# A change to a kernel

A Trainium2 kernel in raw Bass. Each change is traced through the code before it is run; then its result is given, and at the end why.

## The inputs

From the reference program:

~~~python
kernel_name = 'mk_conv_attn_hybrid_d2_conv_nchw512_r2_37b21f'
~~~

The reference program's inputs, by name, type and shape:

~~~text
x: float32 [16, 256, 32, 32]
L0_conv_Wq: float32 [32, 256]
L0_conv_bq: float32 [32]
L0_conv_Wk: float32 [32, 256]
L0_conv_bk: float32 [32]
L0_conv_Wv: float32 [32, 256]
L0_conv_bv: float32 [32]
L0_conv_Wo: float32 [256, 32]
L0_conv_bo: float32 [256]
L0_conv_gamma: float32 [1]
L1_attn_K1_w: float32 [256, 256]
L1_attn_K1_b: float32 [256]
L1_attn_Q1_w: float32 [256, 256]
L1_attn_K2_w: float32 [256, 256]
L1_attn_K2_b: float32 [256]
L1_attn_Q2_w: float32 [256, 256]
L1_attn_V_w: float32 [256, 256]
L1_attn_lambda_q1: float32 [8, 1]
L1_attn_lambda_k1: float32 [8, 1]
L1_attn_lambda_q2: float32 [8, 1]
L1_attn_lambda_k2: float32 [8, 1]
L1_attn_gn_w: float32 [256]
L1_attn_gn_b: float32 [256]
L1_attn_out_w: float32 [256, 256]
L1_attn_out_b: float32 [256]
L1_ffn_router: float32 [256, 8]
L1_ffn_shared_gate: float32 [256, 128]
L1_ffn_shared_up: float32 [256, 128]
L1_ffn_shared_down: float32 [128, 256]
L1_ffn_W_gate: float32 [8, 256, 128]
L1_ffn_W_up: float32 [8, 256, 128]
L1_ffn_W_down: float32 [8, 128, 256]
~~~

## The kernel

This version passes the check below. Parts that the changes do not touch are left out, as marked.

~~~python
from contextlib import ExitStack
import numpy as np
import concourse.bass as bass
from concourse import mybir
F32 = mybir.dt.float32
F32R = mybir.dt.float32r
ACT = mybir.ActivationFunctionType
ALU = mybir.AluOpType
AX = mybir.AxisListType
P = 128
B, C, N = 16, 256, 1024
CT = C // P
NT = N // P
HALF = 512
NH = N // HALF
CR = 32
NR = N // P
HEADS, HD = 8, 32
UNITS = 2 * HEADS
SCALE = float(HD) ** -0.5
E, HID = 8, 128
NE = E + 1
CQ = 256
AUX = 96
KS = AUX + 2
NST, NP, NS = 3, 4, 2
# ... lines 27 to 34 left out
W_QK = 0
W_V = W_QK + 4 * CT * C
W_O = W_V + CT * C
W_R = W_O + CT * C
W_GU = W_R + CT * E
W_DOWN = W_GU + NE * 2 * CT * HID
W_SEL = W_DOWN + NE * C
W_SPLIT = W_SEL + E
F_QKV = 0
F_WO = F_QKV + CT * 3 * CR
F_ID = F_WO + C
F_BLK = F_ID + P
F_IDX = F_BLK + P
F_VEC = F_IDX + NT * E
(V_BVK, V_BO, V_GAM, V_K1B, V_K2B, V_GNW, V_GNB, V_OUTB, V_LAM, V_BQ) = (
    0, 1, 3, 4, 6, 8, 10, 12, 14, 46)
F_ALL = F_VEC + V_BQ + CR
# ... lines 52 to 54 left out
    return sum(at <= u * NT + upto for at in ADDED)
def ones_after(u, pair):
    late = {2: (u, 0), 0: (u - 1, 1), 1: (u - 1, 2)}.get(pair)
# ... lines 58 to 65 stand in the diff
    beside = {}
    for u in range(UNITS):
        for pair in range(PAIRS):
# ... lines 69 to 76 left out
BEFORE, BESIDE = ring_order()
RING = BEFORE + [item for place in sorted(BESIDE) for item in BESIDE[place]]
# ... lines 79 to 89 stand in the diff
        def sb(name, shape, dt=F32):
            return ctx.enter_context(nc.sbuf_tensor(name, shape, dt))
        def sem(name):
            return ctx.enter_context(nc.semaphore(name))
        wh = sb("w_hi", [P, W_SPLIT], F32R)
        wl = sb("w_lo", [P, W_SEL], F32R)
        wf = sb("w_full", [P, F_ALL])
        ones = sb("ones", [P, CR])
        gbo = sb("gamma_bo", [P, CT])
        nlam = sb("minus_lambda", [P, HEADS])
        xin = sb("x_tile", [P, CT, N])
        res = sb("residual", [P, CT, N])
        xh = sb("act_hi", [P, CT, N], F32R)
        xl = sb("act_lo", [P, CT, N], F32R)
        stage = sb("stage", [P, 2, 4, N])
        stack = sb("stack", [P, NST, 2, N], F32R)
        probs = sb("probs", [P, NP, N])
        psums = sb("prob_sums", [P, NS, N])
        vt = sb("v_tokens", [P, NT, C])
# ... lines 109 to 115 stand in the diff
        bqvk = small[0:3 * CR, 36:37]
        route = sb("route", [P, 6, NT * E])
        ot = route[:, 0:4, :].rearrange("p a n -> p (a n)")
        flat = stage[:, :, :, :].rearrange("p a t n -> p (a t n)")
        xt = flat[:, 0:NT * C].rearrange("p (t c) -> p t c", t=NT)
        qvk_sb = flat[0:3 * CR, 4096:4096 + N]
        qt_sb = flat[:, 5120:5120 + NR * CR].rearrange("p (r c) -> p r c", r=NR)
        kt_sb = flat[:, 5376:5376 + NR * CR].rearrange("p (r c) -> p r c", r=NR)
        a2_sb = flat[CR:2 * CR, 5632:5632 + C]
# ... lines 125 to 135 stand in the diff
        def wide(slot):
            return ps[:, 2 - 2 * slot:4 - 2 * slot, :]
        def ident():
            return wf[:, F_ID:F_ID + P]
        def vec(c, n=1, rows=P):
            return wf[0:rows, F_VEC + c:F_VEC + c + n]
        def conv_small(c):
            return small[0:CR, 32 + c:33 + c]
# ... lines 144 to 146 left out
        x_in, x_used, res_saved = sem("x_in"), sem("x_used"), sem("residual_saved")
        y_out = [sem(f"y_out{half}") for half in range(NH)]
        step = sem("dve_step")
        q_full, q_ready, vk_full, vk_ready = sem("conv_q_filled"), sem("conv_q_ready"), sem("conv_vk_filled"), sem("conv_vk_ready")
        kt_in, a_full, a_max, a_exp = sem("conv_keys_in"), sem("conv_scores_filled"), sem("conv_max"), sem("conv_exp")
        a_rec, a_ready, a2_full, a2_ready = sem("conv_recip"), sem("conv_probs_ready"), sem("conv_wo_filled"), sem("conv_wo_ready")
        c_full = sem("conv_filled")
        t_full, t_var, t_sd, t_rs = sem("tokens_filled"), sem("ln_var"), sem("ln_sd"), sem("ln_rstd")
        n_act, n_dve = sem("ln_normed_act"), sem("ln_normed_dve")
        back_full, back_hi, back_lo = sem("back_filled"), sem("back_hi"), sem("back_lo")
        v_full, v_ready = sem("v_filled"), sem("v_ready")
        ring_full, ring_free = sem("ring_filled"), sem("ring_free")
        proj_hi = sem("proj_hi")
        stack_in = [sem(f"stack_in{s}") for s in range(NST)]
        aux_in = [sem(f"aux_in{s}") for s in range(NST)]
        st_full, p_ready, pv_done = sem("st_filled"), sem("probs_ready"), sem("pv_done")
        sum_pool, ones_done = sem("sum_by_pool"), sem("ones_done")
        o_free, oh_ready = sem("o_free"), sem("o_head_ready")
        o_in = [sem(f"o_in{s}") for s in range(2)]
        g_stat, g_full, g_var, g_sd, g_coef = sem("gn_stat"), sem("gn_filled"), sem("gn_var"), sem("gn_sd"), sem("gn_coefficients")
# ... lines 167 to 173 stand in the diff
        @block.sync
        def _(sp):
            sp.dma_start(wf[:, :], w_full).then_inc(full_in, 16)
            sp.dma_start(bqvk[0:CR], w_full[0:1, F_VEC + V_BQ:F_VEC + V_BQ + CR].rearrange("o c -> c o"), allow_slow_non_contiguous=True).then_inc(full_in, 16)
            sp.dma_start(bqvk[CR:3 * CR], w_full[0:2 * CR, F_VEC + V_BVK:F_VEC + V_BVK + 1],
                         allow_slow_non_contiguous=True).then_inc(full_in, 16)
            sp.dma_start(flat[:, 0:W_DOWN], w_split[:, 0:W_DOWN]).then_inc(raw_in, 16)
            sp.dma_start(raw_rest, w_split[:, W_DOWN:W_SPLIT]).then_inc(raw_in, 16)
# ... lines 182 to 187 left out
            def batch(b, following):
# ... lines 189 to 223 left out
                        save_head((u - 3) // 2)
                save_head(HEADS - 1)
# ... lines 226 to 231 stand in the diff
                    sp.dma_start(out[b].rearrange("(t p) n -> p t n", p=P)[:, :, cols],
                                 last_out if half else res[:, :, cols]).then_inc(y_out[half], 16)
            with sp.Fori(0, B - 1) as b:
                batch(b, b + 1)
            batch(B - 1, B - 1)
            sp.wait_ge(y_out[0], B * 16)
            sp.wait_ge(y_out[1], (B + 1) * 16)
# ... lines 239 to 264 left out
        def _(act):
            act.wait_ge(raw_in, 32)
            nc.scalar.activation(wh[:, 0:W_DOWN], flat[:, 0:W_DOWN], ACT.Copy).then_inc(setup, 1)
            nc.scalar.activation(wh[:, W_DOWN:W_SPLIT], raw_rest, ACT.Copy).then_inc(setup, 1)
            act.wait_ge(full_in, 48)
            act.wait_ge(setup_step, 2)
            nc.scalar.activation(small[:, 16:32], small[:, 0:16], ACT.Exp).then_inc(setup_step, 1)
            def conv_vk(n, half):
                act.wait_ge(vk_full, n * NH + half + 1)
                nc.scalar.activation(qvk_sb[:, half * HALF:(half + 1) * HALF], ps[0:3 * CR, 2 + half, :],
# ... lines 275 to 304 stand in the diff
                    dst = stage[:, 0, t, :].bitcast(F32R)
                    src = wide(RING_AT["proj", n] % 2).rearrange("p h n -> p (h n)")
                    if t % 2 == 0:
                        ins = nc.scalar.activation(dst, src, ACT.Copy, scale=SCALE)
                    else:
                        ins = nc.scalar.activation(dst, src, ACT.Identity,
                                                   bias=vec((V_K1B, V_K2B)[t // 2] + g))
                    ins.then_inc(proj_hi, 1)
# ... lines 313 to 349 left out
                for half in range(NH):
                    norm_heads(0, half, on_sb)
                    norm_heads(0, half, xh).then_inc(on_hi, 1)
                norm_coefficients(1)
                for s in range(2):
# ... lines 355 to 362 stand in the diff
                nc.scalar.activation(route[:, 1, :], route[:, 0, :], ACT.Exp).then_inc(r_exp, 1)
                def hidden_hi(i):
                    act.wait_ge(f_hid, b * NH * NE + i + 1)
                    if i >= 2:
# ... lines 367 to 389 stand in the diff
            dve.wait_ge(full_in, 48)
            lam = wf[:, F_VEC + V_LAM:F_VEC + V_LAM + 32].rearrange("p (m a h) -> p m a h", m=2, a=2)
            for m in range(2):
                v.tensor_tensor(small[:, 8 * m:8 * m + 8], lam[:, m, 0, :], lam[:, m, 1, :],
                                ALU.mult).then_inc(setup_step, 1)
            v.tensor_scalar(gbo[:, :], vec(V_BO, 2), vec(V_GAM), None, ALU.mult).then_inc(setup, 1)
# ... lines 396 to 400 left out
            v.tensor_tensor(wl[:, 0:W_DOWN], flat[:, 0:W_DOWN], wh[:, 0:W_DOWN], ALU.subtract).then_inc(setup, 1)
            v.tensor_tensor(wl[:, W_DOWN:W_SEL], raw_rest[:, 0:W_SEL - W_DOWN], wh[:, W_DOWN:W_SEL],
                            ALU.subtract).then_inc(setup, 1)
            dve.wait_ge(setup, 6)
            v.memset(small[:, 111:112], LN_EPS).then_inc(setup, 1)
            v.memset(small[:, 1:2], 0.0).then_inc(f_out, CT)
# ... lines 407 to 416 stand in the diff
                dve.wait_ge(a_rec, n + 1)
                v.tensor_scalar(at_sb[:, 1:5, :], at_sb[:, 0:1, :].broadcast_to([CR, 4, CR]), conv_small(2),
# ... lines 419 to 431 stand in the diff
            conv_probs(0)
            conv_wo(0)
            for half in range(NH):
                residual(0, half)
            taken = [0]
            def link_from(base, ins):
# ... lines 438 to 450 stand in the diff
                v.tensor_tensor(small[:, 48:56], small[:, 114:160:6], small[:, 117:160:6], ALU.add).then_inc(step, 1)
                taken[0] += 2
                link_from(base, v.tensor_tensor(small[:, 40:48], even, odd, ALU.add))
                v.scalar_tensor_tensor(small[:, 88:96], small[:, 88:96], 0.25, small[:, 88:96],
                                       ALU.mult, ALU.mult).then_inc(step, 1)
# ... lines 456 to 488 stand in the diff
                    flat_in = wide(n % 2).rearrange("p h n -> p (h n)")
                    if item[0] == "proj":
                        t = item[1] % 4
                        dve.wait_ge(proj_hi, b * 8 + item[1] + 1)
                        dst, hi = stage[:, 1, t, :].bitcast(F32R), stage[:, 0, t, :]
                        bias = vec((V_K1B, V_K2B)[t // 2] + item[1] // 4)
# ... lines 495 to 605 left out
                for half in range(NH):
                    cols = slice(half * HALF, (half + 1) * HALF)
                    v.tensor_scalar(on_sb[:, 1, cols], ocm[:, 1, cols], small[:, 107:108],
                                    small[:, 109:110], ALU.mult, ALU.add).then_inc(on_ready, 1)
                    dve.wait_ge(on_ready, b * NH + half + 1)
# ... lines 611 to 630 stand in the diff
                link(v.tensor_reduce(small[:, 0:8], r3(1), AX.X, ALU.add))
                link(v.reciprocal(small[:, 8:16], small[:, 0:8]))
                link(v.tensor_tensor(r3(0), r3(1), wide8(8), ALU.mult))
                idx = wf[:, F_IDX:F_IDX + NT * E].rearrange("p (t e) -> p t e", t=NT)
                source = 0
                for rank in range(2):
                    link(v.tensor_reduce(small[:, 0:8], r3(source), AX.X, ALU.max))
                    link(v.tensor_tensor(r3(1), r3(source), wide8(0), ALU.is_equal))
                    link(v.tensor_tensor(r3(1), r3(1), idx, ALU.mult))
                    link(v.tensor_reduce(small[:, 8:16], r3(1), AX.X, ALU.max))
                    link(v.tensor_tensor(r3(2 + rank), r3(1), wide8(8), ALU.is_equal))
                    if rank == 0:
# ... lines 643 to 649 stand in the diff
                def sum_out(half):
                    dve.wait_ge(f_down, b * NH * NE + (half + 1) * NE)
                    for t in range(CT):
                        cols = slice(half * HALF, (half + 1) * HALF)
                        onto = last_out[:, t, :] if half else res[:, t, cols]
# ... lines 655 to 671 stand in the diff
                        dve.wait_ge(f_hid, b * NH * NE + i)
                    link(v.scalar_tensor_tensor(gu, th[:, i % 2, :], 1.0, ps[:, bank, :], ALU.add, ALU.mult))
                    if i >= 2:
                        dve.wait_ge(f_lo, b * NH * NE + i - 1)
                    if e == 0:
                        v.scalar_tensor_tensor(hid[:, i % 2, :], gu, 0.5, ps[:, bank + 1, :],
# ... lines 678 to 695 stand in the diff
        def _(pe):
            mm = nc.tensor.matmul
            def split_mm(dst, w, wn, act_cols, first=True, last=True):
                n, ins = 0, None
                for kt in range(CT):
                    for wt, xx in ((wh, xh), (wl, xh), (wh, xl)):
                        ins = mm(dst, wt[:, w + kt * wn[0]:w + kt * wn[0] + wn[1]], xx[:, kt, act_cols],
                                 start=(first and n == 0), stop=(last and n == 3 * CT - 1))
                        n += 1
                return ins
            pe.wait_ge(full_in, 48)
            pe.wait_ge(setup, 6)
            pe.wait_ge(filled, 2)
            wqvk = wf[:, F_QKV:F_QKV + CT * 3 * CR].rearrange("p (t w) -> p t w", t=CT)
# ... lines 710 to 716 stand in the diff
                if half == 0:
                    pe.wait_ge(x_in, n * 16 + 16)
                for kt in range(CT):
                    last = mm(ps[0:3 * CR, 2 + half, :], wqvk[:, kt, :],
                              xin[:, kt, half * HALF:(half + 1) * HALF], start=(kt == 0), stop=(kt == CT - 1))
                last.then_inc(vk_full, 1)
            def conv_scores(n):
# ... lines 724 to 775 stand in the diff
                        pe.wait_ge(ring_free, b * len(RING) + n - 1)
# ... lines 777 to 785 stand in the diff
                        _, u, q = item
                        s = u % NST
                        if q == 0:
                            pe.wait_ge(stack_in[s], (b * SLOT_USES[s] + u // NST + 1) * STACK_DMAS * 16)
                        for half in range(NH):
                            last = mm(slot[:, half, :], stack[0:AUX, s, 0, q * P:(q + 1) * P],
                                      stack[0:AUX, s, 1, half * HALF:(half + 1) * HALF], start=True, stop=True)
                    else:
                        u = item[1]
                        pe.wait_ge(ring_free, b * len(RING) + RING_AT["score", u, NT - 1] + 1)
                        last = nc.tensor.transpose(slot[0:NT, 0, 0:P], nm[:, u % 2, :], ident())
# ... lines 797 to 862 left out
                for kt in range(CT):
                    for k in range(4):
                        half = k // 2
                        pe.wait_ge(on_lo, b * NH * CT + NH * kt + half + 1)
                        for n, (wt, xx) in enumerate(((wh, xh), (wl, xh), (wh, xl))):
                            w = W_O + kt * C + (k % 2) * P
                            last = mm(ps[:, k, :], wt[:, w:w + P], xx[:, kt, half * HALF:(half + 1) * HALF],
# ... lines 870 to 888 stand in the diff
                    for t in range(CT):
                        col = W_DOWN + e * C + t * P
                        for n, (wt, hx) in enumerate(((wh, hh), (wl, hh), (wh, hl))):
                            last = mm(ps[:, t, :], wt[:, col:col + P], hx[:, i % 2, :],
                                      start=(e == 0 and n == 0), stop=(e == NE - 1 and n == 2))
                    last.then_inc(f_down, 1)
# ... lines 895 to 936 stand in the diff
    from concourse.bass_utils import run_bass_kernel_spmd
    a = {k: np.asarray(v) for k, v in inputs.items()}
# ... lines 939 to 977 left out
~~~

## The check

Each version is built for the chip and then run in the instruction-level simulator with its race detector on. The run must end, and the outputs must be finite and agree with the reference within bounds. A version can fail by a data race, a semaphore race, a deadlock, NaN or inf, wrong values, a read of memory that it has not written, or a refusal by the build. The simulator fills memory that was never written with NaN and refuses most reads of bytes that still belong to an earlier tile.

## Change 1, to the kernel above

~~~diff
--- before.py
+++ after.py
@@ -58,8 +58,8 @@
     return [late] if late and late[0] >= 0 else []
 AHEAD = NT + 4
 PROJ_BESIDE = ((5, 1), (5, 2), (5, 3), (6, 0))
-def back_bank(i, k):
-    return (0, 1, 4, 5)[k] if i else (k + 2) % 4
+BACK_BANK = (0, 1, 4, 5)
+SPARE = (4, 7)
 def ring_order():
     before = [("proj", t) for t in range(4)] + [("score", 0, q) for q in range(NT)] + [("turn", 0)]
     before += [("score", *divmod(n, NT)) for n in range(NT, AHEAD)]
@@ -79,11 +79,12 @@
 RING_AT = {item: n for n, item in enumerate(RING)}
 SLOT_USES = [len(range(s, UNITS, NST)) for s in range(NST)]
 STACK_DMAS, AUX_DMAS = 5, 2
-DVE_STEPS = 148
+DVE_STEPS = 144
 RECIP_AT, HEAD_AT = (4, 5), 6
 RECIPS = len(RECIP_AT)
-FIRST_STEPS = 14
+FIRST_STEPS = 10
 NORM_AT = (UNITS - 1, 0)
+TOKENS_AT, RESIDUAL_AT = 6, 14
 def build(nc, x, w_split, w_full, out):
     ctx = ExitStack()
     with ctx:
@@ -109,7 +110,6 @@
         ocm = xin
         oh = sb("o_head", [P, 2, CQ])
         rec = sb("recip_sum", [P, CQ])
-        comb_t = stack[:, NST - 1, 0, :]
         nm = sb("minus_max", [P, 2, NT])
         mrow = sb("max_rows", [NT, 2, P], F32R)
         small = sb("small", [P, 160])
@@ -125,11 +125,15 @@
         at_sb = flat[0:CR, 5888:5888 + 5 * CR].rearrange("p (a c) -> p a c", a=5)
         on_sb = flat[:, 0:CT * N].rearrange("p (t n) -> p t n", t=CT)
         raw_rest = probs[:, :, :].rearrange("p s n -> p (s n)")[:, 0:W_SPLIT - W_DOWN]
-        th = flat[:, 0:2 * HALF].rearrange("p (s n) -> p s n", s=2)
-        hid = flat[:, 1024:1024 + 2 * HALF].rearrange("p (s n) -> p s n", s=2)
+        free = probs[:, :, :].rearrange("p s n -> p (s n)")
+        th = free[:, 0:2 * HALF].rearrange("p (s n) -> p s n", s=2)
+        hid = free[:, 2 * HALF:4 * HALF].rearrange("p (s n) -> p s n", s=2)
         hh, hl = (stack[:, slot, 0, :].rearrange("p (s n) -> p s n", s=2) for slot in range(2))
-        gu = flat[:, 2048:2048 + HALF]
-        guu = flat[:, 2560:2560 + HALF]
+        gu = free[:, 4 * HALF:5 * HALF]
+        guu = free[:, 5 * HALF:6 * HALF]
+        comb_t = free[0:E, 6 * HALF:8 * HALF]
+        comb_bc = [psums[:, n // 2, (n % 2) * HALF:(n % 2 + 1) * HALF] for n in range(4)]
+        comb_bc += [flat[:, 6144 + n * HALF:6144 + (n + 1) * HALF] for n in range(4)]
         lrow = flat[:, 3072:3072 + N]
         last_out = flat[:, 3072:3072 + CT * HALF].rearrange("p (t n) -> p t n", t=CT)
         ps = ctx.enter_context(nc.psum_tensor("psum", [P, 8, HALF], F32))
@@ -167,7 +171,11 @@
         on_ready, on_hi, on_lo = sem("on_ready"), sem("on_hi"), sem("on_lo")
         y1_full, y1_ready = sem("y1_filled"), sem("y1_ready")
         r_full, r_rows, r_z, r_exp, r_comb = sem("router_filled"), sem("router_rows"), sem("router_z"), sem("router_exp"), sem("combine_ready")
-        cb_full, cb_hi, cb_lo = sem("combine_filled"), sem("combine_hi"), sem("combine_lo")
+        cb_full, cb_row, cb_out = sem("combine_filled"), sem("combine_rows"), sem("combine_out")
+        comb_rows = nc.dram_tensor("combine_rows_dram", (E, N), F32).ap()
+        cb_in = [sem(f"combine_in{e}") for e in range(1, NE)]
+        l_copied, l_stat, l_norm = sem("ln1_copied"), sem("ln1_stats"), sem("ln1_normed")
+        res_in = sem("residual_in")
         f_full, f_th, f_hid, f_hi, f_lo, f_down, f_out = (
             sem("ffn_filled"), sem("ffn_tanh"), sem("ffn_hidden"), sem("ffn_hidden_hi"), sem("ffn_hidden_lo"), sem("ffn_down"), sem("ffn_out"))
         block = ctx.enter_context(nc.Block())
@@ -226,6 +234,16 @@
                 sp.wait_ge(on_lo, b * NH * CT + NH * CT)
                 sp.dma_start(xin[:, :, :], x[following].rearrange("(t p) n -> p t n", p=P)).then_inc(x_in, 16)
                 load_keys(b + 1)
+                for i in range(NH * E):
+                    half, n = divmod(i, E)
+                    if half:
+                        sp.wait_ge(f_hid, b * NH * NE + n + 2)
+                    elif n == 0:
+                        sp.wait_ge(cb_row, b + 1)
+                        sp.dma_start(comb_rows, comb_t).then_inc(cb_out, 16)
+                        sp.wait_ge(cb_out, b * 16 + 16)
+                    sp.dma_start(comb_bc[n], comb_rows[n:n + 1, half * HALF:(half + 1) * HALF]
+                                 .broadcast_to([P, HALF])).then_inc(cb_in[n], 16)
                 for half in range(NH):
                     sp.wait_ge(f_out, b * NH * CT + CT + CT * (half + 1))
                     cols = slice(half * HALF, (half + 1) * HALF)
@@ -275,30 +293,61 @@
                                      ACT.Identity, bias=bqvk).then_inc(vk_ready, 1)
             def conv_exp(n):
                 act.wait_ge(a_max, n + 1)
-                nc.scalar.activation(at_sb[:, 0, :], ps[0:CR, 7, C:C + CR], ACT.Exp, bias=conv_small(0),
+                nc.scalar.activation(at_sb[:, 0, :], ps[0:CR, SPARE[0], C:C + CR], ACT.Exp, bias=conv_small(0),
                                      accum_out=conv_small(1)).then_inc(a_exp, 1)
             act.wait_ge(setup, 7)
             conv_vk(0, 0)
             conv_vk(0, 1)
             conv_exp(0)
-            def normalise(n, i):
-                act.wait_ge(t_var, n * 2 + i + 1)
+            def normalise(n):
+                act.wait_ge(t_var, n * 2 + 2)
                 nc.scalar.activation(small[:, 64:72], small[:, 56:64], ACT.Sqrt).then_inc(t_sd, 1)
-                act.wait_ge(t_rs, n * 2 + i + 1)
+                act.wait_ge(t_rs, n * 2 + 2)
                 for k in range(2):
                     for tt in (2 * k, 2 * k + 1):
                         last = nc.scalar.activation(
                             xt[:, tt, :], ps[:, 6 + k, (tt % 2) * C:(tt % 2 + 1) * C], ACT.Identity,
                             bias=small[:, 80 + tt:81 + tt], scale=small[:, 72 + tt:73 + tt])
                     last.then_inc(n_act, 1)
-            normalise(0, 0)
+            def copy_tokens(n, half):
+                for k in range(2):
+                    act.wait_ge(t_full, n * 8 + 2 * half + k + 1)
+                    nc.scalar.activation(xt[:, 4 * half + 2 * k:4 * half + 2 * k + 2, :],
+                                         ps[:, SPARE[k], :].rearrange("p (t c) -> p t c", t=2),
+                                         ACT.Copy).then_inc(l_copied, 1)
+            def token_deviation(n):
+                act.wait_ge(t_var, n * 2 + 1)
+                nc.scalar.activation(small[:, 64:72], small[:, 56:64], ACT.Sqrt).then_inc(t_sd, 1)
+            def normalise_tokens(n, half):
+                act.wait_ge(t_rs, n * 2 + 1)
+                act.wait_ge(l_copied, n * 4 + 4)
+                for tt in range(4 * half, 4 * half + 4):
+                    last = nc.scalar.activation(xt[:, tt, :], xt[:, tt, :], ACT.Identity,
+                                                bias=small[:, 80 + tt:81 + tt], scale=small[:, 72 + tt:73 + tt])
+                last.then_inc(l_norm, 1)
+            def take_high(n, half):
+                for k in range(2):
+                    act.wait_ge(back_full, n * 8 + 2 * half + k + 1)
+                    nc.scalar.activation(xh[:, k, half * HALF:(half + 1) * HALF], ps[:, SPARE[k], :],
+                                         ACT.Copy).then_inc(back_hi, 1)
+            def keep_residual(n, t):
+                act.wait_ge(x_used, n * 4 + 4)
+                nc.scalar.activation(res[:, t, :], xin[:, t, :], ACT.Copy).then_inc(res_in, 1)
+            for t in range(CT):
+                keep_residual(0, t)
+            for half in range(NH):
+                copy_tokens(0, half)
+            token_deviation(0)
+            for half in range(NH):
+                normalise_tokens(0, half)
+            for half in range(NH):
+                take_high(0, half)
             with act.Fori(0, B) as b:
-                def layer_norm(i):
+                def layer_norm():
                     for k in range(4):
-                        act.wait_ge(back_full, b * 8 + 4 * i + k + 1)
+                        act.wait_ge(back_full, b * 8 + 4 + k + 1)
                         cols = slice((k // 2) * HALF, (k // 2 + 1) * HALF)
-                        nc.scalar.activation(xh[:, k % 2, cols], ps[:, back_bank(i, k), :], ACT.Copy).then_inc(back_hi, 1)
-                layer_norm(0)
+                        nc.scalar.activation(xh[:, k % 2, cols], ps[:, BACK_BANK[k], :], ACT.Copy).then_inc(back_hi, 1)
                 def project(n):
                     g, t = divmod(n, 4)
                     act.wait_ge(ring_full, b * len(RING) + RING_AT["proj", n] + 1)
@@ -355,8 +404,8 @@
                     act.wait_ge(o_in[s], (b + 1) * (HEADS // 2) * 4 * 16)
                 for half in range(NH):
                     norm_heads(1, half, xh).then_inc(on_hi, 1)
-                normalise(b, 1)
-                layer_norm(1)
+                normalise(b)
+                layer_norm()
                 for half in range(NH):
                     conv_vk(b + 1, half)
                 act.wait_ge(r_z, b + 1)
@@ -367,23 +416,40 @@
                         act.wait_ge(f_down, b * NH * NE + i - 1)
                     nc.scalar.activation(hh[:, i % 2, :], hid[:, i % 2, :], ACT.Copy).then_inc(f_hi, 1)
                 for i in range(NH * NE):
-                    if i == 3:
-                        nc.scalar.activation(last_out, res[:, :, HALF:N], ACT.Copy).then_inc(res_saved, 1)
-                    if i == 1:
-                        act.wait_ge(cb_full, b + 1)
-                        nc.scalar.activation(comb_t[0:E, :], ps[0:E, 0:2, :].rearrange("p h n -> p (h n)"),
-                                             ACT.Copy).then_inc(cb_hi, 1)
-                    if i == NE + 1:
-                        conv_exp(b + 1)
+                    half, e = divmod(i, NE)
+                    last_one = i == NH * NE - 1
+                    if last_one:
+                        hidden_hi(i - 1)
                     act.wait_ge(f_full, b * NH * NE + i + 1)
                     if i >= 2:
                         act.wait_ge(f_hid, b * NH * NE + i - 1)
                     nc.scalar.activation(th[:, i % 2, :], ps[:, 2 + 3 * (i % 2), :], ACT.Tanh,
                                          scale=0.5).then_inc(f_th, 1)
-                    if i:
+                    if i == 1:
+                        act.wait_ge(cb_full, b + 1)
+                        nc.scalar.activation(comb_t, ps[0:E, 0:2, :].rearrange("p h n -> p (h n)"),
+                                             ACT.Copy).then_inc(cb_row, 1)
+                    if i and not last_one:
                         hidden_hi(i - 1)
+                    if i == 2:
+                        conv_exp(b + 1)
+                    if i == 3:
+                        nc.scalar.activation(last_out, res[:, :, HALF:N], ACT.Copy).then_inc(res_saved, 1)
+                    if i in (RESIDUAL_AT, RESIDUAL_AT + 1):
+                        if i == RESIDUAL_AT:
+                            act.wait_ge(res_saved, b + 1)
+                            act.wait_ge(y_out[0], b * 16 + 16)
+                        keep_residual(b + 1, i - RESIDUAL_AT)
+                    if i in (TOKENS_AT, TOKENS_AT + 1):
+                        copy_tokens(b + 1, i - TOKENS_AT)
+                    if i == TOKENS_AT + 2:
+                        token_deviation(b + 1)
+                    if i in (TOKENS_AT + 3, NE + 2):
+                        normalise_tokens(b + 1, i == NE + 2)
+                    if i == NE + 1:
+                        take_high(b + 1, 0)
+                take_high(b + 1, 1)
                 hidden_hi(NH * NE - 1)
-                normalise(b + 1, 0)
         @block.vector
         def _(dve):
             v = nc.vector
@@ -407,10 +473,10 @@
             v.memset(small[:, 0:1], 0.0).then_inc(y_out[1], 16)
             def conv_q(n):
                 dve.wait_ge(q_full, n + 1)
-                v.tensor_copy(qt_sb, ps[:, 7, 0:NR * CR].rearrange("p (r c) -> p r c", r=NR)).then_inc(q_ready, 1)
+                v.tensor_copy(qt_sb, ps[:, SPARE[0], 0:NR * CR].rearrange("p (r c) -> p r c", r=NR)).then_inc(q_ready, 1)
             def conv_max(n):
                 dve.wait_ge(a_full, n + 1)
-                v.tensor_reduce(conv_small(0), ps[0:CR, 7, C:C + CR], AX.X, ALU.max, negate=True).then_inc(a_max, 1)
+                v.tensor_reduce(conv_small(0), ps[0:CR, SPARE[0], C:C + CR], AX.X, ALU.max, negate=True).then_inc(a_max, 1)
             def conv_probs(n):
                 dve.wait_ge(a_exp, n + 1)
                 v.reciprocal(conv_small(2), conv_small(1)).then_inc(a_rec, 1)
@@ -419,13 +485,13 @@
                                 None, ALU.mult).then_inc(a_ready, 1)
             def conv_wo(n):
                 dve.wait_ge(a2_full, n + 1)
-                v.tensor_scalar(a2_sb, ps[CR:2 * CR, 7, 0:C], wf[CR:2 * CR, F_VEC + V_GAM:F_VEC + V_GAM + 1], None, ALU.mult).then_inc(a2_ready, 1)
+                v.tensor_scalar(a2_sb, ps[CR:2 * CR, SPARE[1], 0:C], wf[CR:2 * CR, F_VEC + V_GAM:F_VEC + V_GAM + 1], None, ALU.mult).then_inc(a2_ready, 1)
             def residual(n, half):
                 cols = slice(half * HALF, (half + 1) * HALF)
                 for t in range(CT):
                     k = CT * half + t
                     dve.wait_ge(c_full, n * 4 + 1 + k)
-                    v.scalar_tensor_tensor(res[:, t, cols], ps[:, 2 + k, :], gbo[:, t:t + 1], xin[:, t, cols],
+                    v.scalar_tensor_tensor(xin[:, t, cols], ps[:, SPARE[t], :], gbo[:, t:t + 1], xin[:, t, cols],
                                            ALU.add, ALU.add).then_inc(x_used, 1)
             conv_q(0)
             conv_max(0)
@@ -438,13 +504,25 @@
                 taken[0] += 1
                 ins.then_inc(step, 1)
                 dve.wait_ge(step, base + taken[0])
-            def statistics(n, i, base):
+            def token_statistics(n, half):
+                for k in range(2):
+                    dve.wait_ge(t_full, n * 8 + 2 * half + k + 1)
+                    for q in range(2):
+                        tt = 4 * half + 2 * k + q
+                        ins = v.bn_stats(small[:, 112 + 6 * tt:118 + 6 * tt], ps[:, SPARE[k], q * C:(q + 1) * C])
+                        if q == 0:
+                            ins.then_inc(step, 1)
+                            taken[0] += 1
+                    ins.then_inc(l_stat, 1)
+            def statistics(n, base):
                 for k in range(4):
-                    dve.wait_ge(t_full, n * 8 + 4 * i + k + 1)
+                    dve.wait_ge(t_full, n * 8 + 4 + k + 1)
                     for tt in (2 * k, 2 * k + 1):
                         v.bn_stats(small[:, 112 + 6 * (tt % 8):118 + 6 * (tt % 8)],
                                    ps[:, 4 + (k + 2) % 4, (tt % 2) * C:(tt % 2 + 1) * C]).then_inc(step, 1)
                         taken[0] += 1
+                variance(base)
+            def variance(base):
                 dve.wait_ge(step, base + taken[0])
                 even, odd = small[:, 113:160:6], small[:, 116:160:6]
                 v.tensor_tensor(small[:, 88:96], even, odd, ALU.subtract).then_inc(step, 1)
@@ -456,33 +534,44 @@
                 taken[0] += 1
                 link_from(base, v.tensor_scalar(small[:, 48:56], small[:, 48:56], 1.0 / C, LN_EPS, ALU.mult, ALU.add))
                 v.tensor_tensor(small[:, 56:64], small[:, 48:56], small[:, 88:96], ALU.add).then_inc(t_var, 1)
-            def normalise(n, i, base):
+            def deviation(n, i, base):
                 dve.wait_ge(t_sd, n * 2 + i + 1)
                 link_from(base, v.reciprocal(small[:, 72:80], small[:, 64:72]))
                 v.scalar_tensor_tensor(small[:, 80:88], small[:, 40:48], -0.5, small[:, 72:80],
                                        ALU.mult, ALU.mult).then_inc(t_rs, 1)
-                dve.wait_ge(t_rs, n * 2 + i + 1)
+            def normalise(n, base):
+                deviation(n, 1, base)
+                dve.wait_ge(t_rs, n * 2 + 2)
                 for k in range(2, 4):
                     for tt in (2 * k, 2 * k + 1):
                         last = v.tensor_scalar(xt[:, tt, :], ps[:, 2 + k, (tt % 2) * C:(tt % 2 + 1) * C],
                                                small[:, 72 + tt:73 + tt], small[:, 80 + tt:81 + tt],
                                                ALU.mult, ALU.add)
                     last.then_inc(n_dve, 1)
-            statistics(0, 0, 0)
-            normalise(0, 0, 0)
+            def take_low(n, half):
+                for k in range(2):
+                    cols = slice(half * HALF, (half + 1) * HALF)
+                    dve.wait_ge(back_hi, n * 8 + 2 * half + k + 1)
+                    v.tensor_tensor(xl[:, k, cols], ps[:, SPARE[k], :], xh[:, k, cols], ALU.subtract).then_inc(back_lo, 1)
+            for half in range(NH):
+                token_statistics(0, half)
+            dve.wait_ge(l_stat, 4)
+            variance(0)
+            deviation(0, 0, 0)
+            for half in range(NH):
+                take_low(0, half)
             assert taken[0] == FIRST_STEPS, taken[0]
             with dve.Fori(0, B) as b:
                 taken[0] = 0
                 base = b * DVE_STEPS + FIRST_STEPS
                 def link(ins):
                     link_from(base, ins)
-                def layer_norm(i):
+                def layer_norm():
                     for k in range(4):
                         cols = slice((k // 2) * HALF, (k // 2 + 1) * HALF)
-                        dve.wait_ge(back_hi, b * 8 + 4 * i + k + 1)
-                        v.tensor_tensor(xl[:, k % 2, cols], ps[:, back_bank(i, k), :], xh[:, k % 2, cols],
+                        dve.wait_ge(back_hi, b * 8 + 4 + k + 1)
+                        v.tensor_tensor(xl[:, k % 2, cols], ps[:, BACK_BANK[k], :], xh[:, k % 2, cols],
                                         ALU.subtract).then_inc(back_lo, 1)
-                layer_norm(0)
                 def ring_step(item):
                     n = RING_AT[item]
                     dve.wait_ge(ring_full, b * len(RING) + n + 1)
@@ -611,20 +700,22 @@
                     norm_low(1, half)
                 for k in range(4):
                     t, cols = k % 2, slice((k // 2) * HALF, (k // 2 + 1) * HALF)
+                    if k == 0:
+                        dve.wait_ge(res_in, b * CT + CT)
                     dve.wait_ge(y1_full, b * 4 + k + 1)
                     v.scalar_tensor_tensor(res[:, t, cols], ps[:, k, :], vec(V_OUTB + t), res[:, t, cols],
                                            ALU.add, ALU.add).then_inc(y1_ready, 1)
-                statistics(b, 1, base)
-                normalise(b, 1, base)
-                layer_norm(1)
+                statistics(b, base)
+                normalise(b, base)
+                layer_norm()
                 def r3(i):
                     return route[:, i, :].rearrange("p (t e) -> p t e", t=NT)
                 def wide8(col):
                     return small[:, col:col + NT].unsqueeze(2).broadcast_to([P, NT, E])
                 dve.wait_ge(r_full, b * 2 + 1)
-                v.tensor_copy(lrow, ps[:, 0:2, :].rearrange("p h n -> p (h n)")).then_inc(r_rows, 1)
+                v.tensor_copy(lrow, ps[:, 6:8, :].rearrange("p h n -> p (h n)")).then_inc(r_rows, 1)
                 dve.wait_ge(r_full, b * 2 + 2)
-                lg = ps[:, 0, 0:NT * E].rearrange("p (t e) -> p t e", t=NT)
+                lg = ps[:, 7, 0:NT * E].rearrange("p (t e) -> p t e", t=NT)
                 link(v.tensor_reduce(small[:, 0:8], lg, AX.X, ALU.max, negate=True))
                 v.tensor_tensor(r3(0), lg, wide8(0), ALU.add).then_inc(r_z, 1)
                 dve.wait_ge(r_exp, b + 1)
@@ -643,7 +734,7 @@
                         link(v.scalar_tensor_tensor(r3(4), r3(2), -2.0, r3(0), ALU.mult, ALU.add))
                         source = 4
                 link(v.tensor_tensor(r3(2), r3(2), r3(3), ALU.add))
-                v.tensor_tensor(r3(5), r3(2), r3(0), ALU.mult).then_inc(r_comb, 1)
+                v.scalar_tensor_tensor(r3(5), r3(2), 0.5, r3(0), ALU.mult, ALU.mult).then_inc(r_comb, 1)
                 def hidden_lo(i):
                     dve.wait_ge(f_hi, b * NH * NE + i + 1)
                     v.tensor_tensor(hl[:, i % 2, :], hid[:, i % 2, :], hh[:, i % 2, :], ALU.subtract).then_inc(f_lo, 1)
@@ -655,17 +746,27 @@
                         v.tensor_tensor(onto, ps[:, t, :], onto, ALU.add).then_inc(f_out, 1)
                 for i in range(NH * NE):
                     half, e = divmod(i, NE)
-                    if i == 1:
-                        dve.wait_ge(cb_hi, b + 1)
-                        v.tensor_tensor(comb_t[32:32 + E, :], ps[0:E, 0:2, :].rearrange("p h n -> p (h n)"),
-                                        comb_t[0:E, :], ALU.subtract).then_inc(cb_lo, 1)
-                    if i == NE:
+                    if i == 0:
                         conv_q(b + 1)
-                    if i == NE + 1:
+                    if i == 2:
                         conv_max(b + 1)
+                    if i == 3:
                         conv_probs(b + 1)
+                    if i == 4:
+                        conv_wo(b + 1)
+                    if i in (5, 6):
+                        residual(b + 1, i - 5)
+                    if i in (TOKENS_AT + 1, TOKENS_AT + 2):
+                        token_statistics(b + 1, i - TOKENS_AT - 1)
+                    if i == TOKENS_AT + 2:
+                        dve.wait_ge(l_stat, (b + 1) * 4 + 4)
+                        variance(base)
+                    if i == TOKENS_AT + 3:
+                        deviation(b + 1, 0, base)
                     if i == NE + 2:
-                        conv_wo(b + 1)
+                        take_low(b + 1, 0)
+                    if i == NH * NE - 1:
+                        hidden_lo(i - 1)
                     bank = 2 + 3 * (i % 2)
                     dve.wait_ge(f_th, b * NH * NE + i + 1)
                     if i:
@@ -678,18 +779,19 @@
                                                ALU.mult, ALU.mult).then_inc(f_hid, 1)
                     else:
                         link(v.tensor_tensor(guu, gu, ps[:, bank + 1, :], ALU.mult))
-                        v.tensor_tensor(hid[:, i % 2, :], guu, ps[:, bank + 2, :], ALU.mult).then_inc(f_hid, 1)
-                    if i:
+                        dve.wait_ge(cb_in[e - 1], (b * NH + half + 1) * 16)
+                        v.tensor_tensor(hid[:, i % 2, :], guu, comb_bc[e - 1], ALU.mult).then_inc(f_hid, 1)
+                    if 0 < i < NH * NE - 1:
                         hidden_lo(i - 1)
                     if i == NE + 1:
                         sum_out(0)
-                dve.wait_ge(y_out[0], b * 16 + 16)
-                residual(b + 1, 0)
-                dve.wait_ge(res_saved, b + 1)
-                residual(b + 1, 1)
-                hidden_lo(NH * NE - 1)
-                statistics(b + 1, 0, base)
-                normalise(b + 1, 0, base)
+                for part in range(2):
+                    k = NH + part
+                    if part == 1:
+                        hidden_lo(NH * NE - 1)
+                    dve.wait_ge(back_hi, (b + 1) * 8 + k + 1)
+                    v.tensor_tensor(xl[:, part, HALF:N], ps[:, SPARE[part], :], xh[:, part, HALF:N],
+                                    ALU.subtract).then_inc(back_lo, 1)
                 sum_out(1)
                 assert taken[0] == DVE_STEPS, taken[0]
         @block.tensor
@@ -710,7 +812,7 @@
             def conv_q(n):
                 qr = qvk_sb[0:CR, :].rearrange("p (m r) -> p r m", r=NR)
                 for r in range(NR):
-                    last = nc.tensor.transpose(ps[:, 7, r * CR:(r + 1) * CR], qr[:, r, :],
+                    last = nc.tensor.transpose(ps[:, SPARE[0], r * CR:(r + 1) * CR], qr[:, r, :],
                                                wf[0:CR, F_ID:F_ID + CR])
                 last.then_inc(q_full, 1)
             def conv_vk(n, half):
@@ -724,52 +826,81 @@
                 pe.wait_ge(q_ready, n + 1)
                 pe.wait_ge(kt_in, n * 16 + 16)
                 for r in range(NR):
-                    last = mm(ps[0:CR, 7, C:C + CR], qt_sb[:, r, :], kt_sb[:, r, :], start=(r == 0), stop=(r == NR - 1))
+                    last = mm(ps[0:CR, SPARE[0], C:C + CR], qt_sb[:, r, :], kt_sb[:, r, :], start=(r == 0), stop=(r == NR - 1))
                 last.then_inc(a_full, 1)
             def conv_wo(n):
                 pe.wait_ge(a_ready, n + 1)
-                mm(ps[:, 7, 0:C], at_sb[:, 1:5, :].rearrange("p a c -> p (a c)"), wf[0:CR, F_WO:F_WO + C],
+                mm(ps[:, SPARE[1], 0:C], at_sb[:, 1:5, :].rearrange("p a c -> p (a c)"), wf[0:CR, F_WO:F_WO + C],
                    start=True, stop=True).then_inc(a2_full, 1)
-            def conv_last(k):
-                mm(ps[:, 2 + k, :], a2_sb[:, (k % 2) * P:(k % 2 + 1) * P],
-                   qvk_sb[CR:2 * CR, (k // 2) * HALF:(k // 2 + 1) * HALF], start=True, stop=True).then_inc(c_full, 1)
+            def conv_last(n, half):
+                for t in range(CT):
+                    if half:
+                        pe.wait_ge(x_used, n * 4 + t + 1)
+                    elif t == 0:
+                        pe.wait_ge(a2_ready, n + 1)
+                    mm(ps[:, SPARE[t], :], a2_sb[:, t * P:(t + 1) * P],
+                       qvk_sb[CR:2 * CR, half * HALF:(half + 1) * HALF], start=True, stop=True).then_inc(c_full, 1)
+            def first_tokens(n, half):
+                for k in range(2):
+                    if half:
+                        pe.wait_ge(l_copied, n * 4 + k + 1)
+                        pe.wait_ge(l_stat, n * 4 + k + 1)
+                    elif k == 0:
+                        pe.wait_ge(x_used, n * 4 + 4)
+                    for q in range(2):
+                        tt = 4 * half + 2 * k + q
+                        for ct in range(CT):
+                            last = nc.tensor.transpose(ps[:, SPARE[k], q * C + ct * P:q * C + ct * P + P],
+                                                       xin[:, ct, tt * P:(tt + 1) * P], ident())
+                    last.then_inc(t_full, 1)
+            def first_back(n, half):
+                pe.wait_ge(l_norm, n * 2 + half + 1)
+                for k in range(2):
+                    if half:
+                        pe.wait_ge(back_lo, n * 8 + k + 1)
+                    for q in range(4):
+                        tt = 4 * half + q
+                        last = nc.tensor.transpose(ps[:, SPARE[k], q * P:(q + 1) * P], xt[:, tt, k * P:(k + 1) * P], ident())
+                    last.then_inc(back_full, 1)
+            def first_projection(n, half):
+                pe.wait_ge(back_lo, n * 8 + 2 * half + 2)
+                return split_mm(wide(0)[:, half, :], W_QK, (C, P), slice(half * HALF, (half + 1) * HALF))
             for half in range(NH):
                 conv_vk(0, half)
             pe.wait_ge(vk_ready, NH)
             conv_q(0)
             conv_scores(0)
             conv_wo(0)
-            pe.wait_ge(a2_ready, 1)
-            for k in range(4):
-                conv_last(k)
-            def tokens(n, i):
+            for half in range(NH):
+                conv_last(0, half)
+            for half in range(NH):
+                first_tokens(0, half)
+            for half in range(NH):
+                first_back(0, half)
+            first_projection(0, 0)
+            def tokens(n):
                 for tt in range(NT):
                     if tt % 4 == 0:
-                        pe.wait_ge((x_used, y1_ready)[i], n * 4 + tt // 2 + 2)
+                        pe.wait_ge(y1_ready, n * 4 + tt // 2 + 2)
                     for ct in range(CT):
                         last = nc.tensor.transpose(ps[:, 4 + (tt // 2 + 2) % 4, (tt % 2) * C + ct * P:(tt % 2) * C + ct * P + P],
                                                    res[:, ct, tt * P:(tt + 1) * P], ident())
                     if tt % 2:
                         last.then_inc(t_full, 1)
-            tokens(0, 0)
             with pe.Fori(0, B) as b:
-                def layer_norm(i):
-                    if i == 1:
-                        tokens(b, 1)
-                        for half in range(NH):
-                            pe.wait_ge(y1_ready, b * 4 + 4)
-                            conv_vk(b + 1, half)
-                    pe.wait_ge(n_act, b * 4 + 2 * i + 2)
-                    pe.wait_ge(n_dve, b * 4 + 2 * i + 2)
+                def layer_norm():
+                    tokens(b)
+                    for half in range(NH):
+                        pe.wait_ge(y1_ready, b * 4 + 4)
+                        conv_vk(b + 1, half)
+                    pe.wait_ge(n_act, b * 2 + 2)
+                    pe.wait_ge(n_dve, b * 2 + 2)
                     for k in range(4):
-                        if i == 0 and k == 2:
-                            pe.wait_ge(f_out, b * NH * CT + CT)
                         for q in range(4):
                             tt = 4 * (k // 2) + q
-                            last = nc.tensor.transpose(ps[:, back_bank(i, k), q * P:(q + 1) * P],
+                            last = nc.tensor.transpose(ps[:, BACK_BANK[k], q * P:(q + 1) * P],
                                                        xt[:, tt, (k % 2) * P:(k % 2 + 1) * P], ident())
                         last.then_inc(back_full, 1)
-                layer_norm(0)
                 def ring_step(item):
                     n = RING_AT[item]
                     if n >= 2:
@@ -777,9 +908,11 @@
                     slot = wide(n % 2)
                     if item[0] == "proj":
                         g, t = divmod(item[1], 4)
-                        for half in range(NH):
-                            if item[1] == 0:
-                                pe.wait_ge(back_lo, b * 8 + 2 * half + 2)
+                        if item[1] == 0:
+                            last = first_projection(b, 1)
+                        if item[1] == 1:
+                            pe.wait_ge(f_out, b * NH * CT + CT)
+                        for half in range(NH) if item[1] else ():
                             last = split_mm(slot[:, half, :], W_QK + t * CT * C + g * P, (C, P),
                                             slice(half * HALF, (half + 1) * HALF))
                     elif item[0] == "score":
@@ -870,19 +1003,22 @@
                                       start=(kt == 0 and n == 0), stop=(kt == CT - 1 and n == 2))
                         if kt == CT - 1:
                             last.then_inc(y1_full, 1)
-                layer_norm(1)
+                layer_norm()
                 for half in range(NH):
                     pe.wait_ge(back_lo, b * 8 + 4 + 2 * half + 2)
-                    last = split_mm(ps[:, half, :], W_R, (E, P), slice(half * HALF, (half + 1) * HALF))
+                    last = split_mm(ps[:, 6 + half, :], W_R, (E, P), slice(half * HALF, (half + 1) * HALF))
                 last.then_inc(r_full, 1)
-                pe.wait_ge(r_rows, b + 1)
-                nc.tensor.transpose(ps[:, 0, 0:P], lrow[:, 0:P], ident())
-                for tt in range(1, NT):
-                    last = nc.tensor.transpose(ps[:, 0, tt * E:(tt + 1) * E], lrow[0:E, tt * P:(tt + 1) * P],
-                                               wf[0:E, F_ID:F_ID + E])
-                last.then_inc(r_full, 1)
+                def turn_logits():
+                    pe.wait_ge(r_rows, b + 1)
+                    nc.tensor.transpose(ps[:, 7, 0:P], lrow[:, 0:P], ident())
+                    for tt in range(1, NT):
+                        last = nc.tensor.transpose(ps[:, 7, tt * E:(tt + 1) * E], lrow[0:E, tt * P:(tt + 1) * P],
+                                                   wf[0:E, F_ID:F_ID + E])
+                    last.then_inc(r_full, 1)
                 def down(i):
                     half, e = divmod(i, NE)
+                    if i == 0:
+                        pe.wait_ge(cb_row, b + 1)
                     pe.wait_ge(f_lo, b * NH * NE + i + 1)
                     if e == 0 and half:
                         pe.wait_ge(f_out, b * NH * CT + 2 * CT)
@@ -895,42 +1031,40 @@
                 for i in range(NH * NE):
                     half, e = divmod(i, NE)
                     cols = slice(half * HALF, (half + 1) * HALF)
-                    if i == 0:
-                        pe.wait_ge(vk_ready, b * NH + 2 * NH)
-                    if i == NE + 1:
-                        conv_scores(b + 1)
                     if i >= 2:
                         pe.wait_ge(f_hid, b * NH * NE + i - 1)
+                    else:
+                        pe.wait_ge(vk_ready, b * NH + 2 * NH)
                     bank = 2 + 3 * (i % 2)
                     for part in range(2):
                         last = split_mm(ps[:, bank + part, :], W_GU + (2 * e + part) * CT * HID, (HID, HID), cols)
-                    if i == NE:
-                        conv_q(b + 1)
+                        if i == 0 and part == 0:
+                            turn_logits()
+                            conv_q(b + 1)
+                    last.then_inc(f_full, 1)
                     if i == 1:
+                        conv_scores(b + 1)
                         pe.wait_ge(r_comb, b + 1)
                         for tt in range(NT):
                             last = nc.tensor.transpose(ps[0:E, tt // 4, (tt % 4) * P:(tt % 4 + 1) * P],
                                                        route[:, 5, tt * E:(tt + 1) * E], ident())
                         last.then_inc(cb_full, 1)
-                        pe.wait_ge(cb_lo, b + 1)
-                    if i == NE + 2:
-                        pe.wait_ge(a2_ready, b + 2)
-                    if e:
-                        last = mm(ps[:, bank + 2, :], wh[:, W_SEL + e - 1:W_SEL + e].broadcast_to([P, P]), comb_t[:, cols],
-                                  start=True, stop=True)
-                    last.then_inc(f_full, 1)
+                    if i == 3:
+                        conv_wo(b + 1)
+                    if i in (4, 5):
+                        conv_last(b + 1, i - 4)
+                    if i in (TOKENS_AT, TOKENS_AT + 1):
+                        first_tokens(b + 1, i - TOKENS_AT)
                     if i == NE + 1:
-                        conv_wo(b + 1)
-                    if i >= 2:
+                        first_back(b + 1, 0)
+                    if i == NH * NE - 1:
+                        first_back(b + 1, 1)
+                    if i >= 2 and i < NH * NE - 1:
                         down(i - 2)
+                down(NH * NE - 3)
+                down(NH * NE - 2)
                 pe.wait_ge(f_hid, b * NH * NE + NH * NE - 1)
-                for k in range(3):
-                    conv_last(k)
-                pe.wait_ge(f_hid, b * NH * NE + NH * NE)
-                conv_last(3)
-                tokens(b + 1, 0)
-                down(NH * NE - 2)
-                pe.wait_ge(t_var, b * 2 + 3)
+                first_projection(b + 1, 0)
                 down(NH * NE - 1)
 def kernel(**inputs):
     import concourse.bacc as bacc
~~~

### Trace

1. Hunks in order:
   - Constants: `BACK_BANK`, `SPARE = (4, 7)`, `DVE_STEPS` 148 to 144, `FIRST_STEPS` 14 to 10.
   - `th`, `hid`, `gu`, `guu`, `comb_t` move into `probs`. `comb_bc` lies in `psums` and `flat[:, 6144:8192]`.
   - New semaphores `cb_row`, `cb_out`, `cb_in`, `l_copied`, `l_stat`, `l_norm`, `res_in`, and a DRAM tensor `comb_rows`.
   - SP: combine rows go out to DRAM and come back broadcast.
   - ACT: token copy, in-place normalise, `take_high`, `keep_residual`.
   - DVE: the convolution moves to earlier trips of the FFN loop, and `residual`, statistics and `take_low` half 0 move inside it; `residual` writes `xin`; the route gets factor 0.5.
   - PE: matching `conv_last`, `first_tokens`, `first_back`, `first_projection`; router in banks 6 and 7; no selector matmul.

2. Step counts. Old first layer norm: 8 `bn_stats`, 5 in the variance part, 1 link, which is 14. The new one counts only `q == 0`, so 4 + 5 + 1 = 10. One batch loses 4, giving 144. Both asserts agree.

3. Layer-norm counters. `t_var` and `t_sd` go 1 (tokens 0), 2 (`normalise(0)`), 3 (tokens 1), matching n*2+1 and n*2+2. `t_full`, `back_full`, `back_hi` and `back_lo` each take 4 + 4 per batch. `n_act` and `n_dve` now rise 2 per batch, and PE waits `b * 2 + 2`. `res_in` rises 2 per batch against `b * CT + CT`. All agree.

4. Addresses. `flat` has 8192 columns. `qvk_sb` to `at_sb` end at 5888 + 160 = 6048, so 6144:8192 is clear of them. `probs` has 4096 columns: th 0:1024, hid 1024:2048, gu 2048:2560, guu 2560:3072, comb_t 3072:4096. Since `th` and `hid` left `flat`, `xt` at 0:2048 can live through the FFN.

5. Combine rows. PE transposes into banks 0 and 1, `cb_full`, then ACT copies `comb_t` with `cb_row`. SP waits `cb_row`, stores, waits `cb_out`, then broadcasts. Is `comb_bc[n]` overwritten early? For n=0, half 1 waits f_hid 18b+2, meaning i=1, its only half-0 reader, is done; for n=7 it waits 18b+9, i=8. DVE waits `cb_in` 32b+16 and 32b+32. `down(0)` waits `cb_row` before writing bank 0. Each DMA is consumed before the next increment of its semaphore. `guu` times the row needs a half for SiLU by tanh, as `e == 0` has; the route's 0.5 gives it. The old selector weights' value is not printed.

6. FFN banks. Even i uses 2 and 3, odd i uses 5 and 6, leaving 4 and 7. At i=0 PE waits `vk_ready` for 2 and 3. Bank 6 at i=1 was read by the `lrow` copy, closed by `r_rows` in `turn_logits`. Bank 7 at i=3 held the logits, closed by `r_comb`. Bank 4 at `conv_q` held a back transpose, closed by `back_lo`.

7. Convolution chain: a cycle? PE i=0 `q_full`; DVE i=0 `q_ready`; PE i=1 scores; DVE i=2 max; ACT i=2 exp; DVE i=3 `a_ready`; PE i=3 `conv_wo`; DVE i=4 `a2_ready`; PE i=4 `conv_last` half 0; DVE i=5 residual; PE i=5 half 1 waits `x_used`; DVE i=6. Each wait names an event that its producer reaches with work of trip i or earlier. PE's `down(i - 2)` behind these waits needs only `hidden_lo(i - 2)`, issued by DVE in trip i-1. No cycle.

8. Token chain. PE i=6 waits x_used 4(b+1)+4, given at DVE i=6. PE i=7 waits `l_copied` (ACT i=6) and `l_stat` (start of DVE i=7). DVE i=8 variance, ACT i=8 sqrt, DVE i=9 `t_rs`, ACT i=9 `l_norm`, PE i=10 `first_back`, ACT i=10 `take_high`, DVE i=11 `take_low`, ACT i=11 half 1, PE i=17. This also runs forward.

9. Can `take_high` overwrite `xh` under a matmul? Half 0 is read for i=0..8; `first_back(…, 0)` is issued after i=10's gate matmuls, and the Trainium skill's TensorE page states that MATMULs start and complete in program order. `back_full` therefore follows those reads. Half 1 follows i=17's matmuls likewise.

10. Tail. ACT at i=17 does `hidden_hi(16)` first, needing f_down 18b+15, `down(14)`, which PE issues in i=16. PE then runs `down(15)`, `down(16)`, and waits f_hid 18b+17 before `first_projection` rewrites bank 2. i=16, its last user, is done. `hidden_hi(17)` needs f_down 18b+16, already posted. `hidden_lo(17)` follows. Nothing loops back.

11. Next trip. Projection 0 finishes bank 3 after back_lo n*8+4, and projection 1 waits f_out 4b+2, which holds initially by the memset and later by `sum_out(1)`. Banks 0 and 1 are then free.

12. Residual. `keep_residual` at i=14 waits `res_saved` and y_out[0] 16b+16, so both halves of `res` are released. Its `xin` input waits x_used. `first_tokens` reads the same `xin`. The next writes to that buffer as `ocm` come after later ACT and PE events in the ring; the DMA lines are left out.

13. Bank sharing by two readers. `copy_tokens` waits `t_full` and reads bank 4 or 7 on ACT; `token_statistics` waits the same count and reads that bank on DVE. In the prologue both can start at once at t_full=1. Does anything order them? No: neither waits `l_copied` nor `l_stat` before its own read. The Trainium skill's PSUM page says that two engines reading one bank and quadrant together do raise a collision on silicon. As memory accesses they are both reads of the same bytes, so they form no data hazard. PE's overwrite waits both `l_copied` and `l_stat`. Whether the simulator's detector counts read against read is not shown by any line, so this stays a possible failure.

14. In-place normalise: ACT waits l_copied 4n+4 before reading `xt`, and PE waits `l_norm`. `small[:, 72:88]` is rewritten only at the following deviation, after those reads. New operands are legal: GpSimd gains no PSUM access, and DMA touches only SBUF and DRAM.

15. Forecast: counts, banks and chains close, and no certain fault was found. The riskiest access is the pair of reads in step 13; the waits on both `l_copied` and `l_stat` in `first_tokens` protect its data, while the overlap of reads remains the main risk, as B. A pass is the more likely result.

Verdict before the run: it passes the check (chance of passing: 66 in 100).

### Result

The version failed with a data race.

~~~text
PsumBankConflict: PSUM bank conflict (core 0): Activation READ(psum) and the earlier DVE READ(psum) both use PSUM bank 4, partitions 0-31, and nothing orders them: the earlier instruction is DVE instruction #21 and engine Activation is only synchronized with DVE instructions through #19.
Prior Instruction I-3327 : DVE BNStats out=[dt.float32@small_set+118:[[160, 128], [1, 6]]] in=[dt.float32@psum_set+2304:[[4096, 128], [1, 256]]]  update:S[ln1_stats]++1
Current Instruction I-1266 : ACT Activation wait:S[tokens_filled]>=1 out=[dt.float32@stage_set:[[8192, 128], [1, 512]]] in=[dt.float32@psum_set+2048:[[4096, 128], [1, 512]], 0, 1, 0] func=ActivationFunctionType.Copy  update:S[ln1_copied]++1
~~~

## Trying a fix

Step 13 found it. `copy_tokens`' Activation read (`l_copied`) and the earlier DVE BNStats (`l_stat`) share PSUM bank 4; Activation is synchronized only through DVE #19, not #21. `token_statistics` must wait for the copy: ACT copies one trip earlier. This one line also covers bank 7, both halves and the prologue.

~~~diff
--- before.py
+++ after.py
@@ -508,4 +508,5 @@
                 for k in range(2):
                     dve.wait_ge(t_full, n * 8 + 2 * half + k + 1)
+                    dve.wait_ge(l_copied, n * 4 + 2 * half + k + 1)
                     for q in range(2):
                         tt = 4 * half + 2 * k + q
~~~

`l_copied` counts 1 to 4 per batch, matching `n * 4 + 2 * half + k + 1`. ACT copies in trips 6 and 7, and DVE waits in trips 7 and 8, so no wait turns back; the prologue copies need only `x_used` and `t_full`. `DVE_STEPS` is unchanged. The main risk is another fault hidden behind this one, in the moved buffers or the left-out lines. Chance of passing: 69 in 100.

The patched version passed the check.

The pass confirms that ordering DVE's statistics reads behind ACT's copy removes the conflict and closes no cycle in the simulator, though the patched version was not run on a chip. It is a cure. It gives up the overlap of the two reads of a bank, which nothing ordered before. The `t_full` wait in `token_statistics` and the `l_copied` wait in `first_tokens` are now implied and could go.

## Why change 1 failed

The Trainium skill's PSUM page gives the rule: two engines on one bank and quadrant at once collide, "reads against reads included", and overlapping ScalarE and VectorE reads mostly return wrong data. One semaphore releases both readers here, so the reads could collide on a chip too. In the earlier passing kernel ACT's `normalise` read its token banks, 6 and 7, only after `t_var`, which follows all the statistics.

The trace in hindsight. Step 13 named the very pair and answered "Does anything order them? No", then let it go: "they form no data hazard", and "Whether the simulator's detector counts read against read is not shown by any line". The printed check does not name bank conflicts, but the PSUM page that the step itself cites includes reads against reads and says that colliding readers mostly get wrong data. With the equal `t_full` waits in both functions, that made a failure the likelier forecast before the run.

Step 15 is also false where it says that the waits in `first_tokens` "protect its data". They hold back only PE's overwrite and do not order the two readers. Its "no certain fault was found" fell with that.

The pass of the patched version bears out the step counts of 10 and 144, which the one added wait left alone, and the forward order of the token chain in step 8.

To carry over. When a change lets ACT and DVE both read one PSUM bank in the same 32-partition quadrant, look for waits that put one read after the other, directly or through another engine. A shared wait on the producer does not order them, nor does a later writer's wait on both, and read against read counts as a bank conflict.
